# A change to a kernel

A Trainium2 kernel in raw Bass. Each change is traced through the code before it is run; then its result is given, and at the end why.

## The inputs

From the reference program:

~~~python
kernel_name = 'mk_cond_resid_d4_seqx_r2_c4d35f'
~~~

The reference program's inputs, by name, type and shape:

~~~text
x: float32 [16, 512, 512]
cond_1024: float32 [16, 512]
L0_cond_W1: float32 [512, 512]
L0_cond_b1: float32 [512]
L0_cond_W2: float32 [512, 512]
L0_cond_b2: float32 [512]
L1_cond_Wx: float32 [512, 512]
L1_cond_Wh: float32 [512, 512]
L1_cond_b: float32 [512]
L2_cond_W_f: float32 [512, 512]
L2_cond_b_f: float32 [512]
L2_cond_W_i: float32 [512, 512]
L2_cond_b_i: float32 [512]
L2_cond_W_h: float32 [512, 512]
L2_cond_b_h: float32 [512]
L3_cond_base_layer: float32 [512, 512]
L3_cond_w1: float32 [512, 512]
L3_cond_b1: float32 [512]
L3_cond_w2: float32 [512, 8192]
L3_cond_b2: float32 [8192]
L3_cond_ln_g: float32 [512]
L3_cond_ln_b: float32 [512]
~~~

## The kernel

This version passes the check below. Parts that the changes do not touch are left out, as marked.

~~~python
import itertools
from contextlib import ExitStack
import concourse.bass as bass
from concourse import mybir
P = 128
B, T, D = 16, 512, 512
C = D // P
TS = 32
NBLK = T // TS
TOK = B * TS
RANK = 8
PADB = 32
TRIPLE = 3 * RANK
EPS2 = 1e-8
XT = 5
KINDS = "xfic"
# ... lines 17 to 22 left out
OCT = 8
RING = 2
SEG = TS + 1
HALF = B // 2
NT = T // P
# ... lines 28 to 35 left out
ACT_WORK = {1: [("g", 3)], 2: [("x2h", 0), ("x2h", 1)], 3: [("x2h", 2), ("x2h", 3)], 4: [("x", 0)], 5: [("x", 1)], 6: [("x", 2)], 8: [("x", 3)],
            10: [("f", 0)], 12: [("i", 0)], 13: [("x1h", 0)], 14: [("f", 1)], 16: [("i", 1)], 17: [("x1h", 1)], 19: [("g", 0)], 20: [("f", 2)],
            21: [("x1h", 2)], 22: [("i", 2)], 23: [("g", 1)], 26: [("f", 3)], 27: [("x1h", 3)], 28: [("i", 3)], 29: [("g", 2)]}
# ... lines 39 to 49 left out
def moved_up(table, kinds):
    out = {}
    for t, items in table.items():
        for item in items:
            if t < CARRIED:
                out.setdefault(t, []).append((t, item))
            if item[0] not in kinds and t >= CARRIED:
                out.setdefault(t, []).append((t, item))
            elif item[0] in kinds:
                at = (t if t >= CARRIED else t + TS) - AHEAD
                if at < TS:
                    out.setdefault(at, []).append((at + AHEAD, item))
    return out
ACT_LAST = moved_up(ACT_WORK, "fig")
# ... lines 64 to 72 stand in the diff
                 17: [(1, 0, 0)], 21: [(1, 0, 1)], 22: [(1, 0, 2)], 23: [(1, 0, 3)], 26: [(1, 1, 0)], 27: [(1, 1, 1)], 30: [(1, 1, 2)], 31: [(1, 1, 3)]}
TOTALS = {5: (2, 1), 9: (2, 2), 17: (2, 3), 31: (1, 0)}
TOTALS_LAST = {5: (2, 1), 9: (2, 2), 17: (2, 3), 27: (1, 0)}
BY_DVE = 2 * TS
FIRST_REST = 8
def rest_at(first, gap=2):
    return {FIRST_REST + 16 * e + first + gap * m: (m, e + 1) for e in range(2) for m in range(C)}
# ... lines 80 to 87 left out
ACT_FIRST = {2: [("x1h1", 0)], 3: [("x1h1", 1)], 4: [("x1h1", 2)], 5: [("x1h1", 3)], 12: [("x", 0)],
             16: [("x", 1)], 17: [("u", 0), ("w", 0)], 18: [("u", 1), ("w", 1)], 19: [("u", 2), ("w", 2)], 20: [("x1h", 0), ("u", 3)], 21: [("w", 3)],
             23: [("x", 2), ("x1h", 1), ("x1h", 2)], 24: [("x1h", 3), ("u", 4)], 25: [("w", 4), ("u", 5)], 26: [("w", 5), ("u", 6)],
             27: [("w", 6), ("u", 7)], 28: [("x", 3)], 29: [("w", 7), ("up1", 0)], 30: [("up1", 1), ("up1", 2)], 31: [("up1", 3), ("u", 8), ("w", 8)]}
ACT_SECOND = {0: [("u", 9), ("w", 9), ("u", 10)], 1: [("w", 10), ("u", 11)], 2: [("up0", 0), ("x2h", 0)], 3: [("x", 0), ("up0", 1)], 4: [("x", 1), ("x2h", 1)],
              5: [("up0", 2), ("x2h", 2)], 6: [("x", 2), ("up0", 3)], 7: [("x2h", 3), ("w", 11)], 8: [("x", 3), ("u", 12)], 9: [("w", 12), ("u", 13)],
              10: [("f", 0)], 11: [("w", 13), ("u", 14)], 12: [("i", 0), ("w", 14)], 13: [("u", 15), ("w", 15)], 14: [("f", 1)], 15: [("x1h", 0)]}
# ... lines 95 to 103 left out
for _t, _items in DVE_FIRST_LATE.items():
    if len(_items) > 1:
        DVE_FIRST_EARLY.setdefault(_t, []).append(_items.pop())
for _g in range(C - 1):
    DVE_FIRST_LATE.setdefault(5 + (9 * (C * _g + C - 1) + 4) // 5, []).append(("l", _g))
SLOTS = B * C
SUMS = C * 2 * B
def build(nc, a, out):
    with ExitStack() as ctx:
# ... lines 113 to 118 left out
        x2_d, n_d = (nc.dram_tensor(s, [B, P, C, T], F32, kind="Internal").ap() for s in ("x2_d", "n_d"))
# ... lines 120 to 122 left out
        ident, twice = sb("ident", [P, P]), sb("twice", [P, P])
# ... lines 124 to 126 left out
        hbuf = sb("hbuf", [P, RING * OCT, C, B])
# ... lines 128 to 131 left out
        scanS = [sb(f"scanS{e}", [P, 2, T]) for e in range(2)]
        wh_hi, wh_lo = (s[:].bitcast(F16).rearrange("p e (f d) -> p (e f) d", d=D) for s in scanS)
        with ExitStack() as early:
            late1, nst = (early.enter_context(nc.sbuf_tensor(name, [P, C, D], F32)) for name in ("late1", "nst"))
        x1hi, x1lo = sb("x1hi", [P, C, TOK], F32R), sb("x1lo", [P, C, TOK], F32R)
        x1h, x1l = sb("x1h", [P, C, TOK], F16), sb("x1l", [P, C, TOK], F16)
# ... lines 138 to 145 left out
        gst = sb("gst", [P, C, B, SEG])
# ... lines 147 to 151 left out
        pout = sb("pout", [P, C, B, SEG])
# ... lines 153 to 157 left out
        gain, offset = (bias6[:, n, :].unsqueeze(2).to_broadcast([P, C, B]) for n in (4, 5))
# ... lines 159 to 162 left out
        total, inv, sup = sb("total", [P, 7]), sb("inv", [P, C + NBLK]), sb("sup", [P, C + NBLK])
# ... lines 164 to 171 left out
        hgT, zs = sb("hgT", [P, C, PADB]), sb("zs", [P, P])
        lower, sign = sb("lower", [P, 5]), sb("sign", [P, 1])
        stat, ones = sb("stat", [B, 4]), sb("ones", [1, P])
        scale = sb("scale", [B, B])
        sfx, left, fresh = sb("sfx", [P, 2, B, SEG]), sb("left", [P, C, B, NBLK]), sb("fresh", [P, B, NBLK])
        recb, aux, spare, konst = ps("recb", [P, TOK]), ps("aux", [P, TOK]), ps("spare", [P, TOK]), ps("konst", [P, TOK])
# ... lines 178 to 185 stand in the diff
        cols = spare[:, P:P + C * B].rearrange("p (c b) -> p c b", c=C)
        xat = bank[1][:].rearrange("p (c r b) -> p c r b", c=C, r=RANK)
        lrp = [bank[2], bank[3]]
        hps, gate2, gate2s = (konst[:, e * C * B:(e + 1) * C * B].rearrange("p (c b) -> p c b", c=C) for e in range(3))
        zt = spare[:, 0:P]
        restart = spare[:, HALF * SEG:(HALF + B // 4) * SEG]
        pz = spare[:, 0:HALF * SEG]
        bounds = spare[:, (HALF + B // 4) * SEG:TOK]
        w1T, w2T, w1h, wx, wh = stage1[:], chunked(xw[1]), xt[2][:], xt[4][:], gates[:, 0:C]
        raw = {"x": wx, "f": xt[3][:], "i": rawi[:], "c": xt[4][:]}
        ring = [flat(stage2[:]), flat(stage1[:]), flat(gates[:, 0:C])]
# ... lines 197 to 201 left out
        nin = [chunked(xw[0]), late1[:]]
        xin = [xt[2][:], xt[3][:]]
        x3hi, x3lo = [x3h0, x3h1], [x3l0, x3l1]
        xlast = xt[(NBLK - 1) % XT]
        oout = [scanS[t // 2][:, t % 2, :] for t in range(NT)]
        own = chunked(xw[1])
        spread_f, spread_i = (flat(s[:]).bitcast(F32).rearrange("p (e t) -> p e t", t=TOK) for s in (x2h, x2l))
        flast, ilast, rlast = ([s[:, m, :] if m < 2 else more[:, m - 2, :] for m in range(C)]
                               for s, more in ((fbuf, spread_f), (ibuf, spread_i), (rbuf, own[:, 0:2])))
        pz2, restart2 = own[:, 2, 0:B // 4 * SEG], own[:, 3, 0:B // 4 * SEG]
# ... lines 212 to 214 left out
        group = [slice(0, HALF), slice(HALF, HALF + B // 4), slice(HALF + B // 4, B)]
# ... lines 216 to 221 left out
        yp = [recb[:, 0:P], turned]
        ahead = [konst[:, HALF * TS + e * C * NBLK:HALF * TS + (e + 1) * C * NBLK].rearrange("p (c q) -> p c q", q=NBLK) for e in range(2)]
        obank = bank + [spare]
        def suffix_of(m, h):
            n = group[h].stop - group[h].start
            return sfx[:, m, group[h], :] if m < 2 else own[:, m, B // 4 * SEG:(B // 4 + n) * SEG].rearrange("p (b t) -> p b t", t=SEG)
# ... lines 228 to 233 left out
        s_am, s_bd, s_ws, s_up, s_hx, s_tok, s_seedv = (sem("v_" + s) for s in "s_am s_bd s_ws s_up s_hx s_tok s_seedv".split())
# ... lines 235 to 239 left out
        (s_x1, s_x1h, s_x1l, s_xp, s_xw, s_rec, s_seed, s_pre, s_h, s_hb, s_hs, s_x2, s_x2h, s_x2l, s_lowd, s_f, s_i, s_c, s_fs, s_is, s_gs, s_r, s_fr,
         s_in, s_g, s_n, s_zero, s_car, s_P, s_X) = (
            sem("r_" + s) for s in ("s_x1 s_x1h s_x1l s_xp s_xw s_rec s_seed s_pre s_h s_hb s_hs s_x2 s_x2h s_x2l s_lowd s_f s_i s_c s_fs s_is s_gs s_r s_fr "
                                    "s_in s_g s_n s_zero s_car s_P s_X").split())
        d_x, d_n, d_X = ([sem(f"r_d_{s}{m}") for m in range(C)] for s in ("x", "n", "X"))
        s_S, s_t, s_vs, s_F, s_pp, s_rr, s_ci, s_V, s_cr, s_gp, s_x6, s_lowp, s_e3, s_e3h, s_e3l = (
            sem("u_" + s) for s in "s_S s_t s_vs s_F s_pp s_rr s_ci s_V s_cr s_gp s_x6 s_lowp s_e3 s_e3h s_e3l".split())
# ... lines 247 to 249 left out
        d_e = {k: [sem(f"t_d_e{k}{q}") for q in range(2)] for k in "nx"}
        d_t = {k: [[sem(f"t_d_{k}{q}{h}") for h in range(2)] for q in range(2)] for k in "nx"}
        d_xbs, d_out = [sem(f"t_d_xbs{q}") for q in range(2)], [sem(f"t_d_out{t}") for t in range(NT)]
        (s_cb, s_lf, s_H, s_x3, s_x3h, s_x3l, s_pm, s_yp, s_yh, s_yf, s_yl, s_op, s_o, s_ol) = (
            sem("t_" + s) for s in "s_cb s_lf s_H s_x3 s_x3h s_x3l s_pm s_yp s_yh s_yf s_yl s_op s_o s_ol".split())
# ... lines 255 to 257 left out
        def swept(m, h):
            return 2 * C * (NBLK - 1) + rank(m, h)
        def known(q):
            return 8 * max(2, q)
        def rank(m, h):
            return h * C + m + 1
        def scanned(m, h):
            return 4 * C * (NBLK - 1) + rank(m, h) + (m + 1 if h == 0 else C)
        def final(m, h):
            return C * (NBLK - 1) + rank(m, h)
# ... lines 268 to 272 left out
        def _(sp):
# ... lines 274 to 367 left out
            for j in range(1, NBLK):
# ... lines 369 to 379 left out
                if j == NBLK - 1:
# ... lines 381 to 384 left out
                    sp.wait_ge(s_rec, TS * (NBLK - 1))
                    sp.wait_ge(s_pre, TS * (NBLK - 1))
                    sp.wait_ge(s_seed, TS * (NBLK - 1) - BY_DVE)
                    for k, dst, src in (("n", nin, n_d), ("x", xin, x2_d)):
                        sp.dma_start(dst[0][:, :, 0:early], src[0, :, :, 0:early]).then_inc(d_e[k][0], 16)
# ... lines 390 to 396 left out
            sp.dma_start(nin[1][:, :, 0:early], n_d[1, :, :, 0:early]).then_inc(d_e["n"][1], 16)
# ... lines 398 to 405 left out
            for q in range(2):
                sp.dma_start(nin[q][:, :, early:mid], n_d[q, :, :, early:mid]).then_inc(d_e["n"][q], 16)
# ... lines 408 to 411 left out
            sp.dma_start(xin[0][:, :, early:mid], x2_d[0, :, :, early:mid]).then_inc(d_e["x"][0], 16)
            sp.dma_start(xin[1][:, :, 0:mid], x2_d[1, :, :, 0:mid]).then_inc(d_e["x"][1], 16)
# ... lines 414 to 439 left out
            for b in range(B):
# ... lines 441 to 447 left out
                if b + 2 in (HALF, HALF + B // 4):
                    for m in range(C):
                        sp.wait_ge(d_n[m], 16 * (NBLK + (1 if b + 2 == HALF else 2)))
                        sp.wait_ge(d_X[m], 16 * (NBLK + (1 if b + 2 == HALF else 2)))
# ... lines 452 to 467 left out
        def _(pe):
# ... lines 469 to 471 left out
            def step(j, t):
# ... lines 473 to 493 left out
                last.then_inc(s_rec, 1)
# ... lines 495 to 508 left out
            def group_part(n, lo, hi, j):
# ... lines 510 to 523 left out
                for e in range(lo, hi):
# ... lines 525 to 528 left out
                    if n == C and term == 0:
                        pe.wait_ge(s_x2h, C * b + k + 1)
# ... lines 531 to 547 left out
            def last_high_part(n, e, lo, hi):
# ... lines 549 to 551 left out
                if n == 0 and e % 2 == 0:
                    pe.wait_ge(s_x2h, C * (NBLK - 1 if lo == 0 else NBLK) + k + 1)
# ... lines 554 to 575 left out
            def turn(src, dst):
                nc.tensor.transpose(dst, src[:], ident[:]).then_inc(s_turn, 1)
# ... lines 578 to 603 left out
            for e, k in ((0, 0), (0, 1), (1, 0), (1, 1), (0, 2), (0, 3), (1, 2), (1, 3)):
# ... lines 605 to 613 left out
                elif (e, k) == (1, 2):
                    pe.wait_ge(s_mx, 1)
                    pe.wait_ge(s_turned, 2)
                    nc.tensor.transpose(peak, whs[:, 0:1], ident[:]).then_inc(s_amx, 1)
# ... lines 618 to 634 left out
            nc.tensor.matmul(aux[:, 0:SUMS], whole[0][:, 0, 0:P], x1hi[:, 0, 0:SUMS], start=True, stop=True).then_inc(s_rec, 1)
# ... lines 636 to 671 left out
            def last_low(n):
                kind, m = LAST_GROUPS[n]
                for k in range(C):
                    if n == 0:
                        pe.wait_ge(s_lowd if k < C // 2 else s_lowp, k % (C // 2) + 1)
# ... lines 677 to 703 left out
            def chunk_products(b, m):
# ... lines 705 to 707 left out
                for t in range(NT):
                    if m == 0 and NT * b + t == len(bank):
                        pe.wait_ge(s_P, 2 * C * (NBLK - 1) + C)
# ... lines 711 to 718 left out
            def first_products():
# ... lines 720 to 730 left out
                for m in range(C):
# ... lines 732 to 735 left out
                    for e, (x3, w) in enumerate(((x3hi, bhi), (x3lo, bhi), (x3hi, blo))):
                        last = nc.tensor.matmul(quarter(0, NT - 1)[:], x3[0][:, m, T - P:T], w[:, m, :], start=(m == 0 and e == 0), stop=False)
                    last.then_inc(s_pm, 1)
            for b in range(B):
# ... lines 740 to 750 left out
                for t in range(NT):
                    part = slice(t * PADB, t * PADB + TRIPLE)
                    nc.tensor.matmul(quarter(b, t)[:], ysl[b % 2][part], xbs[b % 2][part], start=False, stop=True,
# ... lines 754 to 758 left out
        def _(act):
            unscale = act.alloc_register("unscale")
            last = NBLK - 1
            def seed(n):
                if n <= BY_DVE or n >= T:
# ... lines 764 to 766 left out
                gate = xw[n // TS % 2][:, n % TS].unsqueeze(2).to_broadcast([P, C, 2, B])
                nc.scalar.activation(sums[n % 2], gate, ACT.Copy, scale=0.5).then_inc(s_seed, 1)
            def tanh(j, t):
                o = (TS * j + t) // OCT
                act.wait_ge(s_pre, TS * j + t + 1)
                if TS * j + t == T - 1:
                    nc.scalar.activation(hbuf[:, t % (RING * OCT)], pre[t % 2][:], ACT.Tanh, scale=unscale).then_inc(s_hb, 1)
                    return
                nc.scalar.activation(hs[:, :, 0, :], pre[t % 2][:], ACT.Tanh, scale=unscale).then_inc(s_h, 1)
                nc.scalar.activation(hps, pre[t % 2][:], ACT.Tanh, scale=unscale).then_inc(s_h, 1)
                seed(TS * j + t + 2)
                if t % OCT == 0 and o >= RING:
                    act.wait_ge(s_x2, o - RING + 1)
                nc.scalar.activation(hbuf[:, t % (RING * OCT)], pre[t % 2][:], ACT.Tanh, scale=unscale).then_inc(s_hb, 1)
            def x1_high(q, m):
# ... lines 782 to 784 left out
                nc.scalar.copy((x1hi if q < 2 else x1h)[:, m, :], xt[q % XT][:, m, :]).then_inc(s_x1h, 1)
            def input_products(q, m):
# ... lines 787 to 791 left out
                nc.scalar.activation(xw[q % 2][:, :, m, :].rearrange("p t b -> p b t"), bank[m % 2 if q == 1 else m][:].rearrange("p (b t) -> p b t", t=TS),
                                     ACT.Identity, bias=sbx[:, m:m + 1], scale=whs[:, 2:3] if q < 2 else gscale[:, q, 0:1]).then_inc(s_xw, 1)
            def x2_high(b, m):
                act.wait_ge(s_x2, C * (b + 1))
                if b:
                    act.wait_ge(s_c, C * b)
                else:
                    act.wait_ge(s_hyp, C * C)
# ... lines 800 to 810 stand in the diff
                if lo == 0:
                    act.wait_ge(s_xp, C * NBLK)
                nc.scalar.copy(tokens(x1h[:, m, :], lo, hi), tokens(xlast[:, m, :], lo, hi)).then_inc(s_x2h, 1)
            def gate(b, kind, m, n):
                act.wait_ge(made[kind], C * b + m + 1)
                if kind == "f" and m == 0:
                    act.wait_ge(s_bd, known(b) if b > 2 else 8)
                scale = gscale[:, b, KINDS.index(kind):KINDS.index(kind) + 1]
                if C * b + m >= 2 and not (b == NBLK - 1 and m >= 2):
                    act.wait_ge(s_g if kind == "f" else s_n, C * b + m - 1)
                if kind == "i":
                    to = ibuf[:, m % 2, :] if b + 1 < NBLK else ilast[m]
                    nc.scalar.activation(to, bank[n % C][:], ACT.Sigmoid, bias=bias["i"][:, m:m + 1], scale=scale).then_inc(s_is, 1)
                elif b + 1 == NBLK:
                    nc.scalar.activation(flast[m], bank[n % C][:], ACT.Sigmoid, bias=bias["f"][:, m:m + 1], scale=scale).then_inc(s_fs, 1)
                else:
                    nc.scalar.activation(fbuf[:, m % 2, :], bank[n % C][:], ACT.Sigmoid, bias=bias["f"][:, m:m + 1], scale=scale)
                    nc.scalar.activation(bank[n % C][:], bank[n % C][:], ACT.Sigmoid, bias=bias["f"][:, m:m + 1], scale=scale).then_inc(s_fs, 1)
            def forget_share(b, m):
                act.wait_ge(s_fr, C * b + m + 1)
                if b:
                    act.wait_ge(s_cr, C * (b - 1) + m + 1)
                    act.wait_ge(s_S, 4 * (C * (b - 1) + m + 1))
                    act.wait_ge(s_P, 2 * (C * (b - 1) + m + 1))
                else:
                    act.wait_ge(s_zero, 2)
                nc.scalar.activation(gst[:, m, :, 1:SEG], fbuf[:, m % 2, :].rearrange("p (b t) -> p b t", t=TS), ACT.Copy, bias=EPS2).then_inc(s_g, 1)
                act.wait_ge(s_g, C * b + m + 1)
                nc.scalar.copy(rbuf[:, m % 2, :].rearrange("p (b t) -> p b t", t=TS), gst[:, m, :, 0:TS]).then_inc(s_gp, 1)
            def total_share(b, m):
# ... lines 841 to 843 left out
                nc.scalar.activation(left[:, m, :, b - 1], sfx[:, m % 2, :, 1], ACT.Copy, scale=sup[:, C - 1:C]).then_inc(s_t, 1)
            def forget_half(m, h):
# ... lines 846 to 848 left out
                act.wait_ge(s_P, 2 * (C * (last - 1) + m + 1))
                nc.scalar.activation(gst[:, m, group[h], 1:SEG], flast[m][:, side[h]].rearrange("p (b t) -> p b t", t=TS),
                                     ACT.Copy, bias=EPS2).then_inc(s_g, 1)
# ... lines 852 to 854 left out
            def total_half(m, h):
                act.wait_ge(s_S, scanned(m, h))
                nc.scalar.activation(left[:, m, group[h], last - 1], suffix_of(m, h)[:, :, 1], ACT.Copy, scale=sup[:, C - 1:C]).then_inc(s_t, 1)
            def weight_up(n):
# ... lines 859 to 863 left out
                nc.scalar.activation(piece, piece, ACT.Copy, scale=sup[:, k:k + 1]).then_inc(s_ws, 1)
            def block_up(q, m):
                if q:
                    act.wait_ge(s_x1l, 2 * C)
                else:
                    act.wait_ge(s_x2, C)
                nc.scalar.activation(xt[q][:, m, :], xt[q][:, m, :], ACT.Copy, scale=sup[:, C + q:C + q + 1]).then_inc(s_up, 1)
# ... lines 871 to 902 left out
            nc.scalar.activation(warm[:], ident[:, 0:1], ACT.Sigmoid)
# ... lines 904 to 922 left out
            for j in range(1, NBLK):
                for t in range(TS):
                    tanh(j, t)
                    plan = [(t, item) for item in (ACT_SECOND if j == 1 else ACT_WORK).get(t, [])] if j + 1 < NBLK else ACT_LAST.get(t, [])
                    for at, (kind, m) in plan:
# ... lines 928 to 933 left out
                        elif kind == "x1h":
# ... lines 935 to 952 left out
                        elif kind == "x2e":
                            last_x2_high(m, 0, BEFORE)
# ... lines 955 to 967 left out
            def x3_high(k):
# ... lines 969 to 974 left out
                cols = slice(T - TS, T) if b == 0 else slice(0, T)
                nc.scalar.copy(x3hi[b % 2][:, m, cols], xin[b % 2][:, m, cols]).then_inc(s_x3h, 1)
            def first_high(m):
                act.wait_ge(s_e3, m + 1)
                act.wait_ge(s_f, C * NBLK)
                nc.scalar.copy(x3hi[0][:, m, 0:T - TS], xin[0][:, m, 0:T - TS]).then_inc(s_e3h, 1)
            def y_high(b):
# ... lines 982 to 987 left out
                nc.scalar.activation(ysh[b % 2], yp[b % 2], ACT.Copy, scale=sign[:]).then_inc(s_yh, 1)
                if b >= 2:
                    act.wait_ge(s_yl, b - 1)
                nc.scalar.activation(yf[b % 2], yp[b % 2], ACT.Copy, scale=lower[:, NT:NT + 1]).then_inc(s_yf, 1)
            def put_out(b, t):
                act.wait_ge(s_op, NT * b + t + 1)
                if b:
                    act.wait_ge(d_out[t], 16 * b)
                elif t == 0:
                    act.wait_ge(s_tok, C)
                    act.wait_ge(s_rec, T)
# ... lines 999 to 1004 stand in the diff
            for h in range(2):
                carry_share(last - 1, 3, h)
            for n in range(2):
                gate(last, *LAST_GROUPS[n], n)
            total_share(last - 1, 2)
            total_share(last - 1, 3)
# ... lines 1011 to 1027 stand in the diff
            forget_half(3, 0)
            first_high(1)
# ... lines 1030 to 1039 stand in the diff
            def high_and_rest(k):
                x3_high(k)
                if k in REST_FORGET:
                    forget_half(*REST_FORGET[k])
                if k in REST_TOTAL:
                    total_half(*REST_TOTAL[k])
            for b in range(1, B):
# ... lines 1047 to 1058 left out
        def _(pool):
            def x1_low(q, m):
                pool.wait_ge(s_x1h, C * q + m + 1)
                if q < 2:
                    nc.gpsimd.tensor_tensor(x1lo[:, m, :], xt[q % XT][:, m, :], x1hi[:, m, :].bitcast(F32), ALU.subtract).then_inc(s_x1l, 1)
                else:
                    nc.gpsimd.tensor_tensor(x1l[:, m, :], xt[q % XT][:, m, :], x1h[:, m, :], ALU.subtract).then_inc(s_x1l, 1)
            def x2_low(b, m):
                pool.wait_ge(s_x2h, C * b + m + 1)
                nc.gpsimd.tensor_tensor(x2l[:, m, :], xt[b % XT][:, m, :], x2h[:, m, :], ALU.subtract).then_inc(s_x2l, 1)
            def add_h(j, s, hi=OCT):
                pool.wait_ge(s_hb, TS * j + OCT * s + hi)
# ... lines 1071 to 1075 left out
                xs = xt[j % XT][:].rearrange("p c (b t) -> p c b t", t=TS)[:, :, :, s * OCT:s * OCT + hi]
                r = s % RING * OCT
                if j:
                    steps = hbuf[:, r:r + hi].rearrange("p t c b -> p (t c b)")
                    nc.gpsimd.tensor_scalar(steps, steps, sup[:, C + j:C + j + 1], None, ALU.mult).then_inc(s_hx, 1)
                    pool.wait_ge(s_hx, C * (j - 1) + s + 1)
                last = nc.gpsimd.tensor_tensor(xs, xs, hbuf[:, r:r + hi].rearrange("p t c b -> p c b t"), ALU.add)
                last.then_inc(s_x2 if hi == OCT else s_x6, 1)
# ... lines 1084 to 1097 left out
            def add_P(b, m):
                pool.wait_ge(s_P, 2 * (C * b + m + 1))
                pool.wait_ge(s_x2l, C * (b + 1))
                xs = xt[b % XT][:, m, :].rearrange("p (b t) -> p b t", t=TS)
                nc.gpsimd.tensor_tensor(xs, xs, pout[:, m, :, 1:SEG], ALU.add).then_inc(s_X, 1)
            def suffix_share(b, m):
                pool.wait_ge(s_cr, C * b + m + 1)
                pool.wait_ge(s_S, 4 * (C * b + m + 1))
                info = nst[:, m, :].rearrange("p (b t) -> p b t", t=TS)
                nc.gpsimd.tensor_tensor(info, info, sfx[:, m % 2, :, 1:SEG], ALU.mult).then_inc(s_vs, 1)
            def weight_low(n):
                k = KINDS[n // C]
                pool.wait_ge(s_w3h, n + 1)
                nc.gpsimd.tensor_tensor(half[k][1][:, n % C, :], raw[k][:, n % C, :], half[k][0][:, n % C, :], ALU.subtract).then_inc(s_w3l, 1)
            nc.gpsimd.memset(ident[:], 0.0).then_inc(s_id, 1)
            nc.gpsimd.memset(ones[:], 1.0).then_inc(s_one, 1)
            pool.wait_ge(s_id, 1)
            nc.gpsimd.affine_select(out=ident[:], in_=ident[:], compare_op=ALU.not_equal, fill=1.0, base=0,
                                    pattern=[[-1, P]], channel_multiplier=1).then_inc(s_id, 1)
            pool.wait_ge(s_id, 2)
            nc.gpsimd.tensor_tensor(twice[:], ident[:], ident[:], ALU.add).then_inc(s_id, 1)
# ... lines 1119 to 1125 left out
            for c in range(C):
                pool.wait_ge(s_wxh, c + 1)
                nc.gpsimd.tensor_tensor(whole[1][:, c, :], wx[:, c, :], whole[0][:, c, :].bitcast(F32), ALU.subtract).then_inc(s_wxl, 1)
# ... lines 1129 to 1145 left out
            def base_doubled():
                pool.wait_ge(d_base, 16)
                pool.wait_ge(s_id, 3)
                for m in range(C):
                    at = slice(m * P, (m + 1) * P)
                    nc.gpsimd.tensor_tensor(braw[:, m, at], braw[:, m, at], twice[:], ALU.add).then_inc(s_b2, 1)
            def base_low(m):
                pool.wait_ge(s_bh, m + 1)
                nc.gpsimd.tensor_tensor(blo[:, m, :], braw[:, m, :], bhi[:, m, :].bitcast(F32), ALU.subtract).then_inc(s_bl, 1)
# ... lines 1155 to 1203 left out
            nc.gpsimd.tensor_tensor(xbl.bitcast(F32R), xbraw, xbh, ALU.subtract).then_inc(s_xbl, 1)
            shares(j - 1, 0)
            suffix_share(j - 2, 3)
            shares(j - 1, 1)
            add_h(j, 1)
            carry_out(j - 1, 0)
            shares(j - 1, 2)
            add_h(j, 2)
# ... lines 1212 to 1220 stand in the diff
            def x3_low(k):
                b, m = k // C, k % C
                pool.wait_ge(s_x3h, k + 1)
                if k == C:
                    pool.wait_ge(s_c, C * NBLK)
                cols = slice(T - TS, T) if b == 0 else slice(0, T)
                nc.gpsimd.tensor_tensor(x3lo[b % 2][:, m, cols], xin[b % 2][:, m, cols], x3hi[b % 2][:, m, cols].bitcast(F32),
                                        ALU.subtract).then_inc(s_x3l, 1)
            def first_low(m):
                pool.wait_ge(s_e3h, m + 1)
                cols = slice(0, T - TS)
                nc.gpsimd.tensor_tensor(x3lo[0][:, m, cols], xin[0][:, m, cols], x3hi[0][:, m, cols].bitcast(F32), ALU.subtract).then_inc(s_e3l, 1)
            def y_low(b):
                pool.wait_ge(s_yh, b + 1)
                pool.wait_ge(s_yf, b + 1)
                nc.gpsimd.tensor_tensor(ysl[b % 2], yf[b % 2], ysh[b % 2].bitcast(F32), ALU.add).then_inc(s_yl, 1)
            last = NBLK - 1
            def forget_product(m, h):
                pool.wait_ge(s_r, PIECES * C * (NBLK - 1) + rank(m, h))
                nc.gpsimd.tensor_tensor(flast[m][:, side[h]], flast[m][:, side[h]], rlast[m][:, side[h]], ALU.mult).then_inc(s_fr, 1)
            def later_share(m, h):
                pool.wait_ge(s_V, swept(m, h))
                pool.wait_ge(s_S, scanned(m, h))
                info = nst[:, m, side[h]].rearrange("p (b t) -> p b t", t=TS)
                nc.gpsimd.tensor_tensor(info, info, suffix_of(m, h)[:, :, 1:SEG], ALU.mult).then_inc(s_vs, 1)
            def add_half(m, h):
                pool.wait_ge(s_P, 2 * C * last + rank(m, h))
                pool.wait_ge(s_lowd, C // 2)
# ... lines 1249 to 1260 stand in the diff
            suffix_share(last - 1, 1)
            add_P(last - 1, 1)
            suffix_share(last - 1, 2)
            add_P(last - 1, 2)
            suffix_share(last - 1, 3)
            add_P(last - 1, 3)
# ... lines 1267 to 1287 stand in the diff
            x3_low(1)
# ... lines 1289 to 1297 stand in the diff
                if k % C == C - 1:
                    y_low(k // C)
                if k in REST_PRODUCT:
                    forget_product(*REST_PRODUCT[k])
                if k in REST_LATER:
                    add_half(*REST_LATER[k])
                    later_share(*REST_LATER[k])
        @block.vector
        def _(dve):
            def x1_gated(q, m):
# ... lines 1308 to 1312 left out
                nc.vector.tensor_tensor(xs, xs, gate[:, m, :].unsqueeze(2).to_broadcast([P, B, TS]), ALU.mult).then_inc(s_x1, 1)
# ... lines 1314 to 1326 left out
            def summed(g, at, n):
                nc.vector.tensor_reduce(total[:, 0:n], bounds[:, at:at + 5 * n].rearrange("p (n e) -> p n e", e=5), axis=AX.X, op=ALU.add).then_inc(s_bd, 1)
            def powers(g, lo, hi):
                part = total[:, 0:hi - lo]
                dve.wait_ge(s_bd, 8 * g + 1)
                nc.vector.tensor_scalar(part.bitcast(I32), part.bitcast(I32), 0x7F800000, None, ALU.bitwise_and).then_inc(s_bd, 1)
                dve.wait_ge(s_bd, 8 * g + 2)
                nc.vector.tensor_scalar(inv[:, lo:hi], part, LOW, TOP, ALU.mult, ALU.min).then_inc(s_bd, 1)
                dve.wait_ge(s_bd, 8 * g + 3)
                nc.vector.tensor_scalar(sup[:, lo:hi].bitcast(I32), inv[:, lo:hi].bitcast(I32), -1, 254 << 23, ALU.mult, ALU.add).then_inc(s_bd, 1)
# ... lines 1337 to 1339 left out
            def outer(to, by_kind, by_block):
                shape = [P, 3, C]
                nc.vector.tensor_tensor(to, by_kind.unsqueeze(1).to_broadcast(shape), by_block.unsqueeze(2).to_broadcast(shape), ALU.mult).then_inc(s_bd, 1)
# ... lines 1343 to 1357 left out
            def gate_sum(b, m):
# ... lines 1359 to 1364 left out
                nc.vector.scalar_tensor_tensor(rbuf[:, m % 2, :], bank[GROUPS.index(("f", m)) % C][:], EPS2, ibuf[:, m % 2, :], ALU.add, ALU.add).then_inc(s_gs, 1)
# ... lines 1366 to 1373 left out
            def new_info(b, m):
# ... lines 1375 to 1379 left out
                nc.vector.scalar_tensor_tensor(bank[n % C][:], bank[n % C][:], cbias[:, b, m:m + 1], ibuf[:, m % 2, :],
                                               ALU.add, ALU.mult).then_inc(s_n, 1)
            def carry_in(b, m):
# ... lines 1383 to 1385 left out
                nc.vector.scalar_tensor_tensor(first, carried[:, m, :], ratio[:, b:b + 1], first, ALU.mult, ALU.add).then_inc(s_ci, 1)
            def sweep(b, m, h):
# ... lines 1388 to 1396 left out
                nc.vector.tensor_tensor_scan(nst[:, m, cols], rbuf[:, m % 2, cols], bank[GROUPS.index(("c", m)) % C][:, cols],
                                             0.0, ALU.mult, ALU.add).then_inc(s_V, 1)
            def carry(b, m, h):
                part = slice(h * HALF, (h + 1) * HALF)
                if C * b + m + h:
                    dve.wait_ge(s_P, 2 * (C * b + m) + h)
# ... lines 1403 to 1405 left out
                nc.vector.tensor_scalar(pz.rearrange("p (b t) -> p b t", t=SEG)[:, :, 0], src, ratio[:, b:b + 1], None, ALU.mult).then_inc(s_car, 1)
            def decay(b, m, h):
                part = slice(h * HALF, (h + 1) * HALF)
# ... lines 1409 to 1412 left out
                if b == NBLK - 2 and m >= 2 and h == 0:
                    dve.wait_ge(s_P, 2 * (C * b + m))
                begin = zb[h] if b == NBLK - 2 and m >= 2 else pz
                dst, src = (s[:, m, part, :].rearrange("p b t -> p (b t)") for s in (pout, gst))
                nc.vector.tensor_tensor_scan(dst, src, begin, 0.0, ALU.mult, ALU.add).then_inc(s_P, 1)
            def suffix(b, m, e):
                part = slice(e * B // 4, (e + 1) * B // 4)
# ... lines 1420 to 1430 left out
                nc.vector.tensor_tensor_scan(dst, src, restart[:, ::-1], inv[:, C - 1:C], ALU.mult, ALU.add).then_inc(s_S, 1)
            def first_seed(n):
# ... lines 1433 to 1437 left out
                if n > 2:
                    dve.wait_ge(s_pre, n - 1)
# ... lines 1440 to 1475 left out
            def factors(g):
# ... lines 1477 to 1480 left out
                nc.vector.tensor_tensor(lr[g % 2], lrp[g % 2][:].rearrange("p (d r) -> p r d", r=RANK),
                                        c2s[:, g, :].rearrange("p (d r) -> p r d", r=RANK), ALU.add).then_inc(s_lr, 1)
# ... lines 1483 to 1512 left out
            nc.vector.tensor_reduce(lower[:, NT:NT + 1], lower[:, 0:NT], axis=AX.X, op=ALU.add).then_inc(s_id, 1)
            dve.wait_ge(s_id, 7)
            nc.vector.tensor_scalar(sign[:], lower[:, NT:NT + 1], -2.0, 1.0, ALU.mult, ALU.add).then_inc(s_id, 1)
            dve.wait_ge(d_crow, 16)
            nc.vector.tensor_reduce(stat[:, 0:1], crow, axis=AX.X, op=ALU.add).then_inc(s_ln, 1)
# ... lines 1518 to 1520 left out
            nc.vector.scalar_tensor_tensor(cent[:], stat[:, 0:1].to_broadcast([B, D]), -1.0 / D, crow, ALU.mult, ALU.add).then_inc(s_ln, 1)
# ... lines 1522 to 1524 left out
            nc.vector.tensor_scalar(stat[:, 2:3], stat[:, 1:2], 1.0 / D, LN_EPS, ALU.mult, ALU.add).then_inc(s_ln, 1)
            dve.wait_ge(s_turn, 2)
            nc.vector.tensor_scalar(gate2, by_batch, 2.0, None, ALU.add).then_inc(s_turned, 1)
# ... lines 1528 to 1535 left out
            nc.vector.tensor_scalar(scale[:], ident[0:B, 0:B], stat[:, 0:1], None, ALU.mult).then_inc(s_ae, 1)
# ... lines 1537 to 1542 left out
            nc.vector.tensor_tensor(aeT[:, :, 0:B], aeT[:, :, 0:B], offset, ALU.add).then_inc(s_colsT, 1)
# ... lines 1544 to 1551 left out
            nc.vector.tensor_scalar(whr[:, 1:2].bitcast(I32), whr[:, 0:1].bitcast(I32), -1, 254 << 23, ALU.mult, ALU.add).then_inc(s_wh, 1)
# ... lines 1553 to 1564 left out
            nc.vector.scalar_tensor_tensor(wh_lo, wh, whs[:, 2:3], wh_hi, ALU.mult, ALU.subtract).then_inc(s_wh, 1)
            dve.wait_ge(s_turn, 3)
            nc.vector.tensor_scalar(h0wh[:], by_batch, whs[:, 2:3], None, ALU.mult).then_inc(s_turned, 1)
            for m in range(C // 2, C):
                dve.wait_ge(s_xp, m + 1)
                nc.vector.tensor_scalar(xw[0][:, :, m, :].rearrange("p t b -> p b t"), bank[m][:].rearrange("p (b t) -> p b t", t=TS),
                                        whs[:, 2:3], sbx[:, m:m + 1], ALU.mult, ALU.add).then_inc(s_xw, 1)
            dve.wait_ge(s_xw, C)
            dve.wait_ge(s_turned, 3)
            for j in range(NBLK):
                for t in range(TS):
                    if j == 0 and t == 0:
                        nc.vector.tensor_tensor(pre[0][:], xw[0][:, 0], h0wh[:], ALU.add).then_inc(s_pre, 1)
                        dve.wait_ge(s_rec, 1)
                        first_seed(1)
                    else:
                        dve.wait_ge(s_rec, TS * j + t + 1)
                        nc.vector.tensor_reduce(pre[t % 2][:], sums[t % 2].rearrange("p c a b -> p c b a"), axis=AX.X, op=ALU.add).then_inc(s_pre, 1)
# ... lines 1583 to 1591 left out
                    if TS * j + t == T - 1:
                        break
                    dve.wait_ge(s_h, 2 * (TS * j + t) + 2)
                    nc.vector.tensor_tensor(hs[:, :, 1, :], hps, hs[:, :, 0, :], ALU.subtract).then_inc(s_hs, 1)
# ... lines 1596 to 1613 left out
                    if j == NBLK - 2 and 9 <= t < 9 + C:
                        for e in (t - 9,):
                            part = slice(e * PADB, (e + 1) * PADB)
                            nc.vector.tensor_copy(itok[part, :], inv[part, C:].rearrange("p (t e) -> p t e", e=C)[:, :, e]).then_inc(s_tok, 1)
                    if j == 1 and t == 13:
# ... lines 1619 to 1624 left out
                        nc.vector.tensor_copy(restart.rearrange("p (b t) -> p b t", t=SEG)[:, :, 0],
                                              inv[:, C - 1:C].to_broadcast([P, B // 4])).then_inc(s_zero, 1)
                        nc.vector.memset(left[:, :, :, NBLK - 1], 0.0).then_inc(s_zero, 1)
                        nc.vector.memset(fresh[:, :, 0:NBLK - 1], 0.0).then_inc(s_zero, 1)
                        nc.vector.memset(fresh[:, :, NBLK - 1], 1.0).then_inc(s_zero, 1)
            def later_blocks(b, first, end):
                dve.wait_ge(s_F, rank(end - 1, next(h for h in range(3) if b < group[h].stop)))
                nc.vector.tensor_copy(ahead[b % 2][:, first:end, :], left[:, first:end, b, :]).then_inc(s_lf, 1)
            def hidden(k):
                b, m = k // C, k % C
                if m == 0:
                    later_blocks(b, 0, C)
# ... lines 1637 to 1643 stand in the diff
                dve.wait_ge(s_H, k + 1)
# ... lines 1645 to 1654 stand in the diff
                dve.wait_ge(s_X, final(m, 0))
                part = slice(b * TS, (b + 1) * TS)
                nc.vector.tensor_tensor(xin[b][:, m, T - TS:T], xlast[:, m, part], nst[:, m, part], ALU.add).then_inc(s_x3, 1)
            last = NBLK - 1
            def decays(b, m):
                for h in range(2):
                    decay(b, m, h)
            def last_sum(m, h):
# ... lines 1663 to 1668 left out
                nc.vector.scalar_tensor_tensor(rlast[m][:, side[h]], flast[m][:, side[h]], EPS2, ilast[m][:, side[h]],
                                               ALU.add, ALU.add).then_inc(s_gs, 1)
# ... lines 1671 to 1673 left out
            def last_share(m, h):
                dve.wait_ge(s_r, PIECES * C * (NBLK - 1) + rank(m, h))
# ... lines 1676 to 1680 left out
            def later(m, h):
                dve.wait_ge(s_g, final(m, h))
                if h:
                    dve.wait_ge(s_vs, final(m, h - 1))
                    dve.wait_ge(s_t, rank(m, h - 1) + C * (NBLK - 2))
                elif m < 2:
                    dve.wait_ge(s_vs, C * (last - 1) + m + 3)
                    dve.wait_ge(s_t, C * (last - 2) + m + 3)
                for e in range(0, group[h].stop - group[h].start, B // 4):
                    part = slice(group[h].start + e, group[h].start + e + B // 4)
                    dst, src = (s.rearrange("p b t -> p (b t)")[:, ::-1] for s in (suffix_of(m, h)[:, e:e + B // 4, :], gst[:, m, part, :]))
# ... lines 1692 to 1698 stand in the diff
                                            None, ALU.mult).then_inc(s_car, 1)
                dve.wait_ge(s_g, final(m, h))
                dve.wait_ge(s_car, n)
                dve.wait_ge(s_X, C * (last - 1) + m + 1)
                dst, src = (s[:, m, group[h], :].rearrange("p b t -> p (b t)") for s in (pout, gst))
                nc.vector.tensor_tensor_scan(dst, src, begin, 0.0, ALU.mult, ALU.add).then_inc(s_P, 1)
            def following(m, h):
                dve.wait_ge(s_t, rank(m, h) + C * (NBLK - 2))
                dve.wait_ge(s_t, C * (NBLK - 2))
                run, begin = (s[:, group[h], :].rearrange("p b q -> p (b q)")[:, ::-1] for s in (left[:, m], fresh))
                nc.vector.tensor_tensor_scan(run, run, begin, 0.0, ALU.mult, ALU.add).then_inc(s_F, 1)
            def last_info(m, h):
                n, cols = final(m, h), side[h].stop - side[h].start
                info = konst[:, 0:cols]
                dve.wait_ge(s_cb, m + 1)
                if rank(m, h) > 1:
                    dve.wait_ge(s_V, swept(m, h) - 1)
                nc.vector.tensor_tensor(info, cand[:, m, side[h]], ilast[m][:, side[h]], ALU.mult).then_inc(s_n, 1)
                by_batch = info.rearrange("p (b t) -> p b t", t=TS)
                dve.wait_ge(s_n, n)
                dve.wait_ge(s_cr, C * (last - 1) + m + 1)
                nc.vector.scalar_tensor_tensor(by_batch[:, :, 0], carried[:, m, group[h]], ratio[:, last:NBLK], by_batch[:, :, 0],
                                               ALU.mult, ALU.add).then_inc(s_ci, 1)
                dve.wait_ge(s_ci, n - C)
                dve.wait_ge(d_n[m], 16 * last)
                dve.wait_ge(s_gp, n)
                nc.vector.tensor_tensor_scan(nst[:, m, side[h]], rlast[m][:, side[h]], info, 0.0, ALU.mult, ALU.add).then_inc(s_V, 1)
            dve.wait_ge(s_hb, T)
            dve.wait_ge(s_x6, 1)
            steps = hbuf[:, (TS - 2) % (RING * OCT):(TS - 2) % (RING * OCT) + 2].rearrange("p t c b -> p c b t")
            ends = xlast[:].rearrange("p c (b t) -> p c b t", t=TS)[:, :, :, TS - 2:TS]
# ... lines 1730 to 1738 stand in the diff
                suffix(last - d, m, e)
# ... lines 1740 to 1745 stand in the diff
                decays(last - 1, m)
            shares_of(0)
            shares_of(1)
            later(0, 0)
            decay_half(0, 0)
            later(1, 0)
# ... lines 1752 to 1793 left out
def flat(view):
    return view.rearrange("p c d -> p (c d)")
def chunked(steps):
    return steps[:].rearrange("p t c b -> p (t c b)").rearrange("p (c d) -> p c d", c=C)
def kernel(**inputs):
# ... lines 1799 to 1827 left out
    out = nc.dram_tensor("out_0", (B, T, D), F32, kind="ExternalOutput").ap()
# ... lines 1829 to 1831 left out
~~~

## The check

Each version is built for the chip and then run in the instruction-level simulator with its race detector on. The run must end, and the outputs must be finite and agree with the reference within bounds. A version can fail by a data race, a semaphore race, a deadlock, NaN or inf, wrong values, a read of memory that it has not written, or a refusal by the build. The simulator fills memory that was never written with NaN and refuses most reads of bytes that still belong to an earlier tile.

## Change 1, to the kernel above

~~~diff
--- before.py
+++ after.py
@@ -64,9 +64,9 @@
 DVE_EARLY_LAST, DVE_LATE_LAST = (moved_up(t, ("x1", "s", "e", "r", "n", "v", "p", "k")) for t in (DVE_EARLY, DVE_LATE))
 for _t, _item in zip((22, 23, 24, 28), (("k", 1, 0), ("p", 1, 0), ("k", 1, 1), ("p", 1, 1))):
     DVE_EARLY_LAST.setdefault(_t, []).append((TS + 4, _item))
-ACT_LAST.setdefault(27, []).extend((27, ("x2e", m)) for m in (0, 1))
-ACT_LAST.setdefault(28, []).extend((28, ("x2e", m)) for m in (2, 3))
-BEFORE, PART = 3 * OCT, {28: (0, 6), 29: (6, 12), 30: (12, 16), 31: (16, 24)}
+for _m in range(C):
+    ACT_LAST.setdefault(26 + _m, []).append((26 + _m, ("x2e", _m)))
+BEFORE, PART = 3 * OCT, {28: (0, 4), 29: (4, 8), 30: (8, 16), 31: (16, 24)}
 QUARTERS = {21: [(1, 0, 0)], 25: [(1, 0, 1)], 27: [(1, 0, 2)], 30: [(1, 0, 3)], 31: [(1, 1, 0)], 0: [(2, 1, 1)], 2: [(2, 1, 2)],
             3: [(2, 1, 3)], 5: [(2, 2, 0)], 6: [(2, 2, 1)], 7: [(2, 2, 2)], 8: [(2, 2, 3)], 9: [(2, 3, 0)], 11: [(2, 3, 1)], 13: [(2, 3, 2)], 15: [(2, 3, 3)]}
 QUARTERS_LAST = {**{t: items for t, items in QUARTERS.items() if t < 9}, 12: [(2, 3, 0), (2, 3, 1)], 13: [(2, 3, 2)], 16: [(2, 3, 3)],
@@ -178,8 +178,7 @@
         bank = [ps(f"bank{i}", [P, TOK]) for i in range(4)]
         sums = [s[:, 0:SUMS].rearrange("p (c a b) -> p c a b", c=C, a=2) for s in (recb, aux)]
         turned = recb[:, 2 * P:3 * P]
-        zeros = flat(hbuf[:].rearrange("p t c b -> p t (c b)"))[:, 0:2 * HALF * SEG]
-        zb = [zeros[:, e * HALF * SEG:(e + 1) * HALF * SEG] for e in range(2)]
+        zb = [s[:, 0:HALF * SEG] for s in (recb, aux)]
         by_batch = turned.rearrange("p (c b) -> p c b", c=C)[:, :, 0:B]
         peak, spread = recb[0:1, 3 * P:4 * P], recb[:, C * 2 * B:C * 2 * B + 4]
         z, z3 = aux[:, 0:P], spare[:, 0:P]
@@ -800,11 +799,11 @@
                     act.wait_ge(s_up, C + m + 1)
                 nc.scalar.copy(x2h[:, m, :], xt[b % XT][:, m, :]).then_inc(s_x2h, 1)
             def carry_share(b, m, h):
-                n = 2 * (C * b + m) + h if b < last else 2 * C * last + m
-                act.wait_ge(s_hx, C * (NBLK - 1) + 1)
-                act.wait_ge(s_P, n - 1)
+                n, e = (2 * (C * b + m) + h, h) if b < last else (2 * C * last + m, 0)
+                act.wait_ge(s_hx, C * (NBLK - 1) + 2)
+                act.wait_ge(s_P, n - 1 if b < last else n)
                 part = slice(h * HALF, (h + 1) * HALF)
-                nc.scalar.activation(zb[n % 2].rearrange("p (b t) -> p b t", t=SEG)[:, :, 0], pout[:, m, part, TS],
+                nc.scalar.activation(zb[e].rearrange("p (b t) -> p b t", t=SEG)[:, :, 0], pout[:, m, part, TS],
                                      ACT.Copy, scale=ratio[:, b:b + 1]).then_inc(s_car, 1)
             def last_x2_high(m, lo, hi):
                 act.wait_ge(s_x2, C * last + (C if hi == TS else C - 1))
@@ -999,6 +998,9 @@
                 nc.scalar.activation(oout[t], quarter(b, t)[:], ACT.Copy, scale=itok[:, t:t + 1]).then_inc(s_o, 1)
             for m in range(C):
                 last_x2_high(m, BEFORE, TS)
+            act.wait_ge(s_pre, T)
+            for e in range(2):
+                nc.scalar.activation(zb[e], ident[:, 0:1].to_broadcast([P, HALF * SEG]), ACT.Copy, scale=0.0).then_inc(s_hx, 1)
             for h in range(2):
                 carry_share(last - 1, 2, h)
             total_share(last - 1, 1)
@@ -1011,17 +1013,16 @@
             for n in range(2, 4):
                 gate(last, *LAST_GROUPS[n], n)
             carry_share(last, 0, 0)
-            carry_share(last, 1, 0)
             forget_half(0, 0)
             gate(last, *LAST_GROUPS[4], 4)
             total_half(0, 0)
             forget_half(1, 0)
             gate(last, *LAST_GROUPS[5], 5)
             total_half(1, 0)
+            carry_share(last, 1, 0)
             gate(last, *LAST_GROUPS[6], 6)
             forget_half(2, 0)
             gate(last, *LAST_GROUPS[7], 7)
-            carry_share(last, 2, 0)
             first_high(0)
             total_half(2, 0)
             candidate(0)
@@ -1030,10 +1031,11 @@
             candidate(1)
             first_high(2)
             total_half(3, 0)
+            carry_share(last, 2, 0)
             candidate(2)
-            carry_share(last, 3, 0)
             first_high(3)
             candidate(3)
+            carry_share(last, 3, 0)
             for k in range(C):
                 x3_high(k)
             y_high(0)
@@ -1212,9 +1214,8 @@
             carry_out(j - 1, 1)
             shares(j - 1, 3)
             add_h(j, 3, OCT - 2)
-            pool.wait_ge(s_x6, 1)
-            nc.gpsimd.memset(zeros[:], 0.0).then_inc(s_hx, 1)
             carry_out(j - 1, 2)
+            pool.wait_ge(s_x2, C * NBLK)
             suffix_share(j - 1, 0)
             add_P(j - 1, 0)
             carry_out(j - 1, 3)
@@ -1249,12 +1250,6 @@
                 pool.wait_ge(s_lowp, C // 2)
                 xs = xlast[:, m, side[h]].rearrange("p (b t) -> p b t", t=TS)
                 nc.gpsimd.tensor_tensor(xs, xs, pout[:, m, group[h], 1:SEG], ALU.add).then_inc(s_X, 1)
-            def sums_before(k):
-                b, m = k // C, k % C
-                pool.wait_ge(s_F, rank(m, 0))
-                pool.wait_ge(d_e["n"][b], 32)
-                info = nin[b][:, m, 0:T - TS].rearrange("p (q t) -> p q t", t=TS)
-                nc.gpsimd.tensor_tensor(info, info, left[:, m, b, 0:NBLK - 1].unsqueeze(2).to_broadcast([P, NBLK - 1, TS]), ALU.mult).then_inc(s_H, 1)
             for m in range(C // 2, C):
                 pool.wait_ge(s_x2h, C * NBLK + m + 1)
                 nc.gpsimd.tensor_tensor(x1l[:, m, :], xlast[:, m, :], x1h[:, m, :], ALU.subtract).then_inc(s_lowp, 1)
@@ -1267,21 +1262,16 @@
             forget_product(0, 0)
             forget_product(1, 0)
             add_half(0, 0)
-            sums_before(0)
             forget_product(2, 0)
-            sums_before(1)
             first_low(0)
             forget_product(3, 0)
-            sums_before(2)
             first_low(1)
-            sums_before(3)
             first_low(2)
+            first_low(3)
             add_half(1, 0)
-            first_low(3)
             later_share(0, 0)
             add_half(2, 0)
             later_share(1, 0)
-            sums_before(4)
             add_half(3, 0)
             x3_low(0)
             later_share(2, 0)
@@ -1289,9 +1279,6 @@
             later_share(3, 0)
             x3_low(2)
             x3_low(3)
-            sums_before(5)
-            sums_before(6)
-            sums_before(7)
             y_low(0)
             for k in range(C, SLOTS):
                 x3_low(k)
@@ -1637,7 +1624,7 @@
                 dve.wait_ge(s_x3, k)
                 loaded(dve, "n", k)
                 if m == 0:
-                    dve.wait_ge(s_lf, b - 1)
+                    dve.wait_ge(s_lf, 2 * C + b - 1)
                 by_block, total = (s.rearrange("p (q t) -> p q t", t=TS) for s in (nin[b % 2][:, m, :], aux[:]))
                 nc.vector.tensor_tensor(total, by_block, ahead[b % 2][:, m, :].unsqueeze(2).to_broadcast([P, NBLK, TS]), ALU.mult).then_inc(s_H, 1)
                 loaded(dve, "x", k)
@@ -1645,10 +1632,19 @@
                 nc.vector.tensor_tensor(xin[b % 2][:, m, :], xin[b % 2][:, m, :], aux[:], ALU.add).then_inc(s_x3, 1)
             def hidden_before(k):
                 b, m = k // C, k % C
+                later_blocks(b, m, m + 1)
+                if k:
+                    dve.wait_ge(s_e3, k)
+                else:
+                    dve.wait_ge(s_rec, T)
+                dve.wait_ge(d_e["n"][b], 32)
+                dve.wait_ge(s_lf, k + 1)
                 part = slice(0, T - TS)
+                by_block, total = (s.rearrange("p (q t) -> p q t", t=TS) for s in (nin[b][:, m, part], aux[:, part]))
+                nc.vector.tensor_tensor(total, by_block, ahead[b][:, m, 0:NBLK - 1].unsqueeze(2).to_broadcast([P, NBLK - 1, TS]), ALU.mult).then_inc(s_H, 1)
                 dve.wait_ge(d_e["x"][b], 16 if b else 32)
                 dve.wait_ge(s_H, k + 1)
-                nc.vector.tensor_tensor(xin[b][:, m, part], xin[b][:, m, part], nin[b][:, m, part], ALU.add).then_inc(s_e3, 1)
+                nc.vector.tensor_tensor(xin[b][:, m, part], xin[b][:, m, part], aux[:, part], ALU.add).then_inc(s_e3, 1)
             def hidden_last(k):
                 b, m = k // C, k % C
                 dve.wait_ge(s_vs, final(m, 0))
@@ -1692,7 +1688,7 @@
                     nc.vector.tensor_tensor_scan(dst, src, (restart2 if h else restart)[:, ::-1], inv[:, C - 1:C], ALU.mult, ALU.add).then_inc(s_S, 1)
             def decay_half(m, h):
                 n = 2 * C * last + rank(m, h)
-                begin = pz2 if h else zb[m % 2]
+                begin = pz2 if h else zb[0]
                 dve.wait_ge(s_P, n - 1)
                 if h:
                     nc.vector.tensor_scalar(pz2.rearrange("p (b t) -> p b t", t=SEG)[:, :, 0], pout[:, m, group[h], TS], ratio[:, last:NBLK],
@@ -1730,9 +1726,6 @@
             for c in range(C):
                 last_op = nc.vector.scalar_tensor_tensor(ends[:, c], steps[:, c], sup[:, C + last:C + last + 1], ends[:, c], ALU.mult, ALU.add)
             last_op.then_inc(s_x2, 1)
-            for m in range(C // 2):
-                dve.wait_ge(s_x2h, C * NBLK + m + 1)
-                nc.vector.tensor_tensor(x1l[:, m, :], xlast[:, m, :], x1h[:, m, :], ALU.subtract).then_inc(s_lowd, 1)
             for at, item in DVE_LATE_LAST.get(TS - 1, []):
                 work(last, at, item)
             for d, m, e in QUARTERS_LAST.get(TS - 1, []):
@@ -1740,6 +1733,9 @@
             dve.wait_ge(s_seed, T - 1 - BY_DVE)
             nc.vector.memset(pz2, 0.0).then_inc(l_z, 1)
             nc.vector.tensor_copy(restart2, restart).then_inc(l_z, 1)
+            for m in range(C // 2):
+                dve.wait_ge(s_x2h, C * NBLK + m + 1)
+                nc.vector.tensor_tensor(x1l[:, m, :], xlast[:, m, :], x1h[:, m, :], ALU.subtract).then_inc(s_lowd, 1)
             for m in range(2, C):
                 for e in range(4):
                     suffix(last - 1, m, e)
~~~

### Trace

1. Diff, in order.
- `x2e` items: ACT steps 27, 27, 28, 28 become 26..29. `PART` is re-cut to (0,4), (4,8), (8,16), (16,24).
- `zb`: from SBUF `hbuf` to PSUM `recb` and `aux`, 264 fp32 each.
- `carry_share`: slot `e`, `s_hx` target +2, `s_P` wait `n` for the last block.
- ACT zeroes both `zb`, two `s_hx` increments. The ACT tail carries move later.
- Pool: `s_x6` wait and memset go, an `s_x2` wait comes. `sums_before` goes, and `first_low(3)` moves.
- DVE: `hidden` waits on `s_lf` at `2 * C + b - 1`. `hidden_before` copies `ahead`, multiplies into `aux` and adds. `decay_half` uses `zb[0]`. The `s_lowd` loop moves.

2. Early high parts. ACT at t=26 waits `s_x2 >= 60+3 = 63`, the pool's `add_h(15,2)`, which needs `s_hb` 480+24=504. The `hbuf` write of step 23 is already issued. That pool call follows `shares(14,2)`. `QUARTERS` 21 becoming 17 suggests `AHEAD` of 4, which puts ("g",2) at 25, before 26. The DVE tables are left out. No printed line makes the earlier wait circular.

3. `PART` sums to 24 units without gap. If eight units form a group and two share a k, units 0..3 at t=28 need k=0,1 (ACT 26, 27), and units 4..7 at t=29 need k=2,3 (ACT 28, 29). Before, units 0..5 at t=28 needed k=2 from ACT 28. The same distance remains, as `tanh(j, t)` precedes the items on ACT.

4. Size and legality of `zb`. HALF*SEG = 8*33 = 264, so 1056 bytes, inside a 2 KiB bank. The scan reads `gst` from SBUF and `begin` from PSUM, one PSUM tensor input. ACT writes are fp32. ACT `Copy` of `ident` with scale 0.0 gives finite zeros, as `ident` holds 0 and 1.

5. Are the zeros written while `sums` is live? `act.wait_ge(s_pre, T)` means the DVE finished its last reduction, which followed `s_rec` T. Seeds come from ACT or from the early DVE steps. Both banks are idle.

6. Can `s_hx` be met by different increments? The pool contributes 4 per j for 15 blocks, 60. ACT adds 61 and 62 only after `last_x2_high(m, BEFORE, TS)`, which waits `s_x2 >= 64`. The 64th is the DVE's `last_op`, behind `s_x6 >= 1`, which the pool's last `add_h` gives after its `s_hx` wait at 60. So no pool wait sees an ACT increment. `carry_share` wants 62, both zeroings.

7. Carries of block 14. m=2: n=116, 117 with slots 0, 1. The wait `s_P >= n-1` retires the scan two back, for m=3 the last user of slot h. The printed `decay` takes `zb[h]` under the same condition. ACT writing `recb` while the DVE reads `aux` touches two banks. For h=1 of m=2 and h=0 of m=3 the banks again differ: n=118 waits for 117, so scan 116 has left `recb`.

8. Carries of block 15. m=0: wait 120, all block 14 scans. m=1: wait 121, `decay_half(0,0)` done. m=3: wait 123. All use `recb`, so each write follows the previous scan, and `dve.wait_ge(s_car, n)` with n=121..124 holds each scan until its write. The slot discipline is sound.

9. Does ACT order lock up? `carry_share(last,1,0)` follows `total_half(1,0)`, which already needs `later(1,0)`, issued after `decay_half(0,0)`. `forget_half(0,0)` is earlier. Nothing new there. `carry_share(last,2,0)` now follows `total_half(3,0)`, and the m=3 carry follows `first_high(3)` and `candidate(3)`. That needs the DVE to issue `later(3,0)` before `decay_half(2,0)`, and `hidden_before(3)` before `decay_half(3,0)`. Lines 1752 to 1793 are left out, so this stays open.

10. Pool order. `pool.wait_ge(s_x2, 64)` before `suffix_share(14,0)` depends on the DVE reaching `last_op`. The quarters of block 14 on the DVE before that are m=0 and the first three of m=1, using `sfx` slots 0 and 1, freed by block 13's shares, issued earlier on the pool. Quarters for m=2 come after. No circle is printed. `first_low(3)` before `add_half(1,0)`: `sums_before(3)` stood there before too, and the ACT carry for m=2 already needs `decay_half(1,0)`, which asks only `s_X` of block 14.

11. `hidden_before`, k=0: `later_blocks(0,0,1)` waits `s_F >= 1`, copies, then `s_lf >= 1`. `d_e["n"][0]` 32 is kept from the removed block. The product has `nin` from SBUF and `ahead` from `konst`, one PSUM input, output 480 fp32 in `aux`. The add waits `s_H >= 1`. k=1 waits `s_e3 >= 1`, so `aux` was read before its rewrite. k=7: `s_e3 >= 7`, `s_lf >= 8`, `s_H >= 8`.

12. Is `aux` still `zb[1]` then? Its last reader is `decay(14,3,1)`. `decay_half(0,0)` waits `s_P >= 120` before the printed tail goes on. If `hidden_before(0)` follows it, the read is over, and `s_F` depends on block 15's totals, which come later.

13. `hidden` at b=2: the early calls gave 8 on `s_lf`, the current copy makes 9, and the wait is 8+2-1=9. b=15: 8+14=22, matched. `s_H` still gets 8 increments before `hidden`. `ahead` spans columns 256..383 of `konst`. `last_info` uses at most 0..255, on the same engine.

14. Does the PE write `yp[0]` = `recb[:, 0:P]` while `zb[0]` lives? ACT runs `x3_high(0)` after the m=3 carry, and the pool's `x3_low(0)` follows `add_half(3,0)`, which waits for `decay_half(3,0)`. A y product that uses full x3 data is therefore late enough. The lines of `first_products` that use early columns are left out, and whether they touch `yp` is unseen.

15. `s_lowd` moves behind the quarters and the `pz2` setup. It still waits for `s_x2h` 64+m+1. `add_half` and `last_low` wait on it by count, and the preceding DVE work at step 31 belongs to block 14 or to finished groups.

16. Weighing: the counts 62, 120..124 and 9 all agree. The riskiest new access is the shared `zb[0]` in `recb`, closed by `act.wait_ge(s_P, n - 1 if b < last else n)` and the `s_car` wait. What remains is a possible deadlock from the later carries, or a clash with `yp[0]`, both resting on unseen lines. The forecast is a pass, with deadlock as the main alternative.

Verdict before the run: it passes the check (chance of passing: 69 in 100).

### Result

The version passed the check. It also gave the right result on a Trainium2 chip.

## Why change 1 passed

A near version failed with a data race:

~~~text
PsumBankConflict: PSUM bank conflict (core 0): DVE WRITE(aux) and the earlier Activation WRITE(aux) both use PSUM bank 1, partitions 0-31, and nothing orders them: the earlier instruction is Activation instruction #2629 and engine DVE is only synchronized with Activation instructions through #2627.
Prior Instruction I-28488 : ACT Activation wait:S[r_s_P]>=122 out=[dt.float32@aux_set:[[512, 128], [33, 8]]] in=[dt.float32@pout_set+1616:[[2112, 128], [33, 8]], 0, dt.float32@ratio_set+15:[[16, 128], [1, 1]], 0] func=ActivationFunctionType.Copy  update:S[r_s_car]++1
[cut]
~~~

From that version to this one:

~~~diff
--- before.py
+++ after.py
@@ -800,9 +800,9 @@
                 nc.scalar.copy(x2h[:, m, :], xt[b % XT][:, m, :]).then_inc(s_x2h, 1)
             def carry_share(b, m, h):
-                n = 2 * (C * b + m) + h if b < last else 2 * C * last + m
+                n, e = (2 * (C * b + m) + h, h) if b < last else (2 * C * last + m, 0)
                 act.wait_ge(s_hx, C * (NBLK - 1) + 2)
-                act.wait_ge(s_P, n - 1)
+                act.wait_ge(s_P, n - 1 if b < last else n)
                 part = slice(h * HALF, (h + 1) * HALF)
-                nc.scalar.activation(zb[n % 2].rearrange("p (b t) -> p b t", t=SEG)[:, :, 0], pout[:, m, part, TS],
+                nc.scalar.activation(zb[e].rearrange("p (b t) -> p b t", t=SEG)[:, :, 0], pout[:, m, part, TS],
                                      ACT.Copy, scale=ratio[:, b:b + 1]).then_inc(s_car, 1)
             def last_x2_high(m, lo, hi):
@@ -1014,5 +1014,4 @@
                 gate(last, *LAST_GROUPS[n], n)
             carry_share(last, 0, 0)
-            carry_share(last, 1, 0)
             forget_half(0, 0)
             gate(last, *LAST_GROUPS[4], 4)
@@ -1021,8 +1020,8 @@
             gate(last, *LAST_GROUPS[5], 5)
             total_half(1, 0)
+            carry_share(last, 1, 0)
             gate(last, *LAST_GROUPS[6], 6)
             forget_half(2, 0)
             gate(last, *LAST_GROUPS[7], 7)
-            carry_share(last, 2, 0)
             first_high(0)
             total_half(2, 0)
@@ -1033,8 +1032,9 @@
             first_high(2)
             total_half(3, 0)
+            carry_share(last, 2, 0)
             candidate(2)
-            carry_share(last, 3, 0)
             first_high(3)
             candidate(3)
+            carry_share(last, 3, 0)
             for k in range(C):
                 x3_high(k)
@@ -1689,5 +1689,5 @@
             def decay_half(m, h):
                 n = 2 * C * last + rank(m, h)
-                begin = pz2 if h else zb[m % 2]
+                begin = pz2 if h else zb[0]
                 dve.wait_ge(s_P, n - 1)
                 if h:
~~~

The delicate place is `aux`, which has two roles once its use for `sums` is over. It is `zb[1]` for block 14's scans, and it is the output of the DVE product `total` in `hidden_before` and later in `hidden`.

In the near version `carry_share` still wrote `zb[n % 2]`. For m=3 of the last block n = 120+3 = 123, so ACT wrote `aux` after waiting only for `s_P >= 122`. That is the printed instruction: `S[r_s_P]>=122`, `ratio` column 15, output `aux`. The DVE waits for that carry's `s_car` (124) only in `decay_half(3,0)`. A DVE write to `aux` issued between `decay_half(1,0)`, whose scan is what the carry waits for, and that wait is ordered with the carry by neither of these two waits. The message does not name the DVE instruction; the `total` product is likely.

This version's `n, e = ... (2 * C * last + m, 0)` and `begin = pz2 if h else zb[0]` keep all four last-block carries in `recb`. The last `aux` carry is n=119. `decay(14,3,1)` reads it, and `decay_half(0,0)` waits for `s_P >= 120`.

One slot now serves four scans, so the wait becomes `n` (120 to 123). Each later carry also sits further down the ACT queue.

The deciding rule is that ACT and DVE accesses to one PSUM bank and quadrant must be ordered. It stands in the message and in the Trainium skill's page on PSUM.

The trace in hindsight. The forecast was right. Steps 8 and 12 decided it: all last-block carries use `recb`, and `aux` is last read as a zero buffer by `decay(14,3,1)`. Step 16 named `recb` as the riskiest access, while the near run failed on `aux`.

Step 10 is false in "asks only `s_X` of block 14": `decay_half(1,0)` also waits for `s_P >= 121`, its `s_g` count and `s_car >= 122`, besides `s_X >= 58`.

Step 9 left open a deadlock from the later carries, and step 14 a clash with `yp[0]`; the pass settles both for the simulator, and the chip run gave the right result. Step 2 guessed `AHEAD`, step 3 guessed the unit grouping, and step 12 assumed where `hidden_before(0)` stands; these rest on left-out lines.

To carry over. When a PSUM bank used as a ping-pong slot also becomes scratch for another engine, list every late write to that slot and find the wait that orders it with the scratch write. If the slots are then merged into one, check that each refill waits for the immediately preceding reader.
